# A change to a kernel

A Trainium2 kernel in raw Bass. Each change is traced through the code before it is run; then its result is given, and at the end why.

## The inputs

From the reference program:

~~~python
kernel_name = 'mk_perceiver_d2_seqx_r4_4034c3'
~~~

The reference program's inputs, by name, type and shape:

~~~text
x: float32 [2, 64, 1024]
ctx_4096: float32 [2, 1024, 1024]
L0_xattn_W_lin1: float32 [128, 512]
L0_xattn_b_lin1: float32 [128]
L0_xattn_W_lin2: float32 [128, 512]
L0_xattn_b_lin2: float32 [128]
L0_xattn_W_conv1: float32 [64, 128]
L0_xattn_W_conv2: float32 [128, 128]
L0_xattn_W_conv3: float32 [64, 256]
L0_attn_wq: float32 [1024, 1024]
L0_attn_wk: float32 [1024, 1024]
L0_attn_wv: float32 [1024, 1024]
L0_attn_wo: float32 [1024, 1024]
L0_ffn_W_base: float32 [1024, 1024]
L0_ffn_b_base: float32 [1024]
L0_ffn_W_gate: float32 [8, 1024]
L0_ffn_W_thr: float32 [1024]
L0_ffn_b_thr: float32 [1]
L0_ffn_A_w: float32 [8, 16, 1024]
L0_ffn_B_w: float32 [8, 1024, 16]
L1_xattn_Wq: float32 [1024, 4096]
L1_xattn_Wk: float32 [1024, 512]
L1_xattn_Wv: float32 [1024, 512]
L1_xattn_Wo: float32 [4096, 1024]
L1_attn_wq: float32 [4096, 1024]
L1_attn_wk: float32 [1024, 1024]
L1_attn_wv: float32 [1024, 1024]
L1_attn_wo: float32 [1024, 4096]
L1_ffn_router_weight: float32 [64, 1024]
L1_ffn_router_bias: float32 [64]
L1_ffn_expert_bias: float32 [64, 1024]
~~~

## The kernel

This version passes the check below. Parts that the changes do not touch are left out, as marked.

~~~python
from contextlib import ExitStack
import concourse.bass as bass
from concourse import mybir
F32 = mybir.dt.float32
F16 = mybir.dt.float16
I32 = mybir.dt.int32
U32 = mybir.dt.uint32
ALU = mybir.AluOpType
ACT = mybir.ActivationFunctionType
AX = mybir.AxisListType
P = 128
B, C, N = 2, 64, 1024
NBLK = N // P
METHODS = 4
KW = 10
# ... lines 16 to 20 left out
HALF = BP // 2
# ... lines 22 to 28 left out
KT = N // P
KV = N + C
CHUNK = 4096
SLOTS = 3
CTX_OPEN = 28
ARENA = 19616
H0 = 2
WEIGHTS = (["aq0", "aq1", "ak0", "ak1", "av0", "av1", "ao0", "ao1", "base0", "base1"]
           + [f"xq{i}" for i in range(8)] + ["xk", "xv"] + [f"xo{i}" for i in range(8)]
           + [f"sq{i}" for i in range(8)] + ["sk0", "sk1", "sv0", "sv1"] + [f"so{i}" for i in range(8)])
# ... lines 39 to 45 stand in the diff
KVT = 9
SPLIT_FROM = WEIGHTS.index("base0")
SPLIT = WEIGHTS[SPLIT_FROM:]
PARTS = 4
PART = CHUNK // PARTS
WSCALE = 256.0
def build(nc, a, out):
    ctx = ExitStack()
    with ctx:
        def sb(name, shape, dt):
            return ctx.enter_context(nc.sbuf_tensor(name, shape, dt))
        def sem(name):
            return ctx.enter_context(nc.semaphore(name))
        def dram(name, shape, dt=F32):
            return nc.dram_tensor(name, shape, dt, kind="Internal").ap()
        x = sb("x", [P, N], F32)
        ident = sb("ident", [P, P], F32)
# ... lines 63 to 113 left out
        def place(n, *dims):
            lo = spot[0]
            spot[0] += n
            assert spot[0] <= ARENA, spot[0]
            return arena[:, lo:lo + n]
        def heads(ap, n):
            return ap.rearrange("p (h n) -> p h n", n=n)
# ... lines 121 to 123 left out
        aq, ak, av, rot = place(N), place(N), place(N), place(N)
# ... lines 125 to 128 left out
        wgate = place(KT * GATES).rearrange("p (k n) -> p k n", k=KT)
        lora_b, bbase = place(N), place(N)
        gates, lora, loraT, bthr = place(GATES + 1), place(P), place(P), place(1)
        spot[0] = common
        sq = place(4 * N)
        soT = heads(sq, P)
        xqT = place(4 * N).rearrange("p (b h n) -> p b h n", b=B, h=32)
        sqT = heads(arena[:, common + 4 * N:common + 8 * N], P)
        shared = spot[0]
        vlat = place(512)
        xp = place(2 * KV).rearrange("p (k n) -> p k n", k=2)
# ... lines 140 to 147 stand in the diff
        wroute = place(KT * 64).rearrange("p (k n) -> p k n", k=KT)
        ebias, rbias = place(N), place(64)
        route = place(5 * 64).rearrange("p (k n) -> p k n", k=5)
        rT = place(P)
        xqTs = xqT.rearrange("p b h n -> p (b h n)").bitcast(F16).rearrange("p (z b h n) -> p z b h n", z=2, b=B, h=32)
        vlats = vlat.bitcast(F16).rearrange("p (z n) -> p z n", z=2)
        xpTs = xpT.rearrange("p k t n -> p k (t n)").bitcast(F16).rearrange("p k (z t n) -> p k z t n", z=2, t=KVT)
        soTs = sq.bitcast(F16).rearrange("p (z h n) -> p z h n", z=2, h=32)
        gsum = sb("gsum", [P, 2, 4, 4], F32)
        xsum = sb("xsum", [P, 2, 8], F32)
# ... lines 158 to 183 left out
        hTs = wlin[:].rearrange("p w l n -> p (w l n)").bitcast(F16).rearrange("p (z k n) -> p z k n", z=2, k=KT)
# ... lines 185 to 194 left out
        ps_s = ctx.enter_context(nc.psum_tensor("ps_s", [P, 2, 2, 512], F32))
        ps_pt = ctx.enter_context(nc.psum_tensor("ps_pt", [P, 2, 512], F32))
        ps_o = ctx.enter_context(nc.psum_tensor("ps_o", [P, 512], F32))
        ps_vh = ctx.enter_context(nc.psum_tensor("ps_vh", [P, 512], F32))
# ... lines 199 to 204 left out
        y_ps = (ps_vh[:], ps_f)
        x_bank = (ps_o, ps_vh)
        proj_bank = (ps_o[:], ps_h)
        keys_d = dram("keys_d", (64, P))
        feat_d = [dram(f"feat_d{l}", (P, N)) for l in range(2)]
        sorted_d = [dram(f"sorted_d{r}", (METHODS * N, C)) for r in range(RUNS)]
        names = ("xk_lo xk_hi ctx0_lo ctx0_hi xv_in ctx1_in ctx2_in ctx3_in x_in ident_in coord_in const_in vchain minmax_ready minmax_all pow_ready pow_done ln_ready feat_out0 "
                 "keyT_ps keycol_ready keys_out keyrow_in keyrow_free rank_ready fnT_ps fnT_ev "
                 "fsr_in fsT_ps fsT_ev fc_in fh_ready wp_ps wp_ev c16_ready c32_ready hc_ps hc_ready "
                 "counted key_ready fsp_ready stats_ready ctx_ps ctx_ev "
                 "wp_low xt_ready s_done y_done t_done att_done hrow_ev o_done row_max sub_done exp_done row_sum recip_ready norm_done "
# ... lines 216 to 224 stand in the diff
        slot_in = [sem(f"slot_in{i}") for i in range(SLOTS)]
        ctx_place = {"xk": ring[:, 0, :], "ctx0": ring[:, 2, :], "xv": ring[:, 1, :],
                     "ctx1": vals[:, NBLK:2 * NBLK, :].rearrange("p k n -> p (k n)"),
                     "ctx2": arena[:, fs_off:fs_off + CHUNK], "ctx3": ring[:, 2, :]}
        SPLITS = ["xk", "ctx1", "xv", "ctx2", "ctx3"]
        spare_at = {"xk": hc_off, "xv": mx_off, "ctx1": fsr_off, "ctx2": fsr_off + N, "ctx3": o_off}
# ... lines 231 to 252 left out
        def split_parts(nm):
            c = SPLIT.index(nm)
            if c < SPLIT.index("xo0"):
                lo = high_spot + CHUNK // 2 * (c % 2)
                high = arena[:, lo:lo + CHUNK // 2]
            elif nm == "xo0":
                high = arena[:, 0:CHUNK // 2]
            else:
                high = keysT[:].rearrange("p h n -> p (h n)")[:, CHUNK // 2 * (c % 4):CHUNK // 2 * (c % 4 + 1)]
            slot = ring[:, loads[nm][0], :]
            low = slot.bitcast(F16).rearrange("p (q z n) -> p q z n", q=PARTS, z=2)[:, :, 0, :]
            return high.bitcast(F16).rearrange("p (q n) -> p q n", q=PARTS), low, slot.rearrange("p (q n) -> p q n", q=PARTS)
# ... lines 265 to 292 left out
        def _(sp):
            def first_parts(part):
                for nm in FIRST[0:2]:
                    c = slice(CHUNK // 2 * part, CHUNK // 2 * (part + 1))
                    sp.dma_start(ctx_place[nm][:, c], a["wstream"][stream_row[nm]][:, c]).then_inc(S[f"{nm}_{('lo', 'hi')[part]}"], 16)
            sp.dma_start(coord, a["coords"]).then_inc(S["coord_in"], 16)
            sp.dma_start(x[:], a["x"]).then_inc(S["x_in"], 16)
            sp.dma_start(ident[:], a["ident"]).then_inc(S["ident_in"], 16)
            first_parts(0)
            for dst, src in ((lower[:], "lower"),
# ... lines 303 to 305 left out
                sp.dma_start(dst, a[src]).then_inc(S["const_in"], 16)
# ... lines 307 to 318 left out
            def centres_in(r):
# ... lines 320 to 329 left out
                for t in range(2):
                    for h in range(2):
                        src = feat_d[layer]
# ... lines 333 to 401 left out
        def xt_body(pool, u):
# ... lines 403 to 410 left out
            for f in range(2):
# ... lines 412 to 415 left out
                dst = xt[:, u % 2, :, KW * HALF * f:KW * HALF * (f + 1)].rearrange("p t (n k) -> p t n k", k=KW)
# ... lines 417 to 422 left out
        def _(pool):
# ... lines 424 to 475 left out
            def split_kv(lo, hi):
                for i in range(lo, hi):
                    raw, low, high = kv_tile(i)
                    if i:
                        pool.wait_ge(S["kv_split"], i)
                    nc.gpsimd.tensor_copy(kv_tmp, raw).then_inc(S["kv_hi"], 1)
                    pool.wait_ge(S["kv_hi"], i + 1)
                    nc.gpsimd.tensor_tensor(low, raw, kv_tmp, ALU.subtract).then_inc(S["kv_lo"], 1)
                    pool.wait_ge(S["kv_lo"], i + 1)
                    nc.gpsimd.tensor_copy(high, kv_tmp).then_inc(S["kv_split"], 1)
# ... lines 486 to 532 left out
        def sorted_transposes(pe, r, q):
# ... lines 534 to 542 left out
            for k in range(4):
                src = fsp[r][:, 4 * h + k, 128 * t:128 * t + 128]
# ... lines 545 to 547 left out
        def _(pe):
# ... lines 549 to 593 left out
            def scores(u, par, layer):
# ... lines 595 to 605 left out
                for half in range(2):
# ... lines 607 to 609 left out
                    for g in range(4):
                        for k in range(2):
                            for j in range(4):
# ... lines 613 to 615 left out
                                for hb in range(2):
                                    xs = xt[64 * hb:64 * hb + 64, par, k, TROWS * a:TROWS * (a + 1)]
                                    c0 = 32 * (2 * g + k)
# ... lines 619 to 621 left out
            def values(u, par, layer, i):
# ... lines 623 to 629 left out
                bank = y_bank[i % 2]
                for jj in range(per):
                    a = per * i + jj
                    for hl in range(2):
                        for qd in (0, 2, 1, 3):
                            hb, k = divmod(qd, 2)
# ... lines 636 to 647 left out
            def attend(u, par, layer):
# ... lines 649 to 653 left out
                for g in range(4):
                    for j in range(4):
                        a, c0 = tile_at(layer, g, j), P * g + 32 * j
# ... lines 657 to 734 left out
            norms = [0]
            def transpose_tokens(n):
                for h in range(2):
                    pe.wait_ge(S["hn_ready"], 2 * n + h + 1)
                    for k in range(4):
                        mm = nc.tensor.transpose(ps_pt[:, h, k * P:(k + 1) * P], hn[:, (4 * h + k) * P:(4 * h + k + 1) * P], ident[:])
                    mm.then_inc(S["hT_ps"], 1)
                norms[0] = n
            def token_tiles():
                for k in range(KT):
                    if k % 4 == 0:
                        pe.wait_ge(S["hT_ev"], 2 * min(norms[0], 2) + k // 4 + 1)
# ... lines 747 to 753 stand in the diff
                w = chunk(pe, nm)
                bank = bank_for(nm)
                for k in token_tiles():
                    mm = nc.tensor.matmul(bank, hT[:, k, :], w[:, k, :], start=k == 0, stop=k == KT - 1)
                mm.then_inc(S["proj_ps"], 1)
            def split_terms(nm, stationary, emit):
                c = SPLIT.index(nm)
                high, low, _ = split_parts(nm)
                for part in range(PARTS):
                    pe.wait_ge(S["wide_lo"], PARTS * c + part + 1)
                    emit(part, stationary[0], high[:, part], True)
                    emit(part, stationary[0], low[:, part], True)
                pe.wait_ge(S["hT_lo"], 2 * norms[0])
                for part in range(PARTS):
                    emit(part, stationary[1], high[:, part], False)
            def project_split(nm):
                bank = bank_for(nm)
                pe.wait_ge(S["hT_hi"], 2 * norms[0])
                count = [0]
                def emit(part, l, w, first):
                    for k in range(2 * part, 2 * part + 2):
                        count[0] += 1
                        mm = nc.tensor.matmul(bank, l[:, k, :], w[:, 512 * (k % 2):512 * (k % 2) + 512],
                                              start=count[0] == 1, stop=count[0] == 3 * KT)
# ... lines 778 to 783 stand in the diff
                    mm = nc.tensor.matmul(bank[:, 0:cols], hT[:, k, :], w[:, k, :], start=k == 0, stop=k == KT - 1)
# ... lines 785 to 795 stand in the diff
                mm.then_inc(S["turn_ps"], 1)
            def group_scores(n):
                if n >= 2:
                    pe.wait_ge(S["g_masked"], n - 1)
                bank = ps_s[:, 0, n % 2]
# ... lines 801 to 816 left out
            def group_outputs(n):
                pe.wait_ge(S["g_tev"], n + 1)
                if n >= AGROUPS + 2:
                    pe.wait_ge(S["g_olo"], n - 1 - AGROUPS)
                elif n >= 2:
                    pe.wait_ge(S["g_oev"], n - 1)
                bank = proj_bank[n % 2]
# ... lines 824 to 833 left out
            def output_split(names, j):
                c = SPLIT.index(names[j])
                high, low, _ = split_parts(names[j])
                last = j == len(names) - 1
                for h, k in [(h, k) for h in range(2) for k in range(4)] if last else [(h, k) for k in range(4) for h in range(2)]:
                    pe.wait_ge(S["wide_lo"], PARTS * c + k + 1)
# ... lines 840 to 844 left out
                    if last and (h, k) == (0, 3):
                        mm.then_inc(S["y0_ps"], 1)
                mm.then_inc(S["y_ps"] if last else S["w_used"], 1)
            def output_chunk(names, j, oT):
# ... lines 849 to 853 left out
                for h, k in [(h, k) for h in range(2) for k in range(4)] if last else [(h, k) for k in range(4) for h in range(2)]:
# ... lines 855 to 857 left out
                    if last and (h, k) == (0, 3):
                        mm.then_inc(S["y0_ps"], 1)
                mm.then_inc(S["y_ps"] if last else S["w_used"], 1)
            def groups(lo, hi, names, oT, values):
                per = (hi - lo) // len(names)
                def map_chunk(n):
                    if n >= lo and (n - lo) % per == per - 1:
                        pe.wait_ge(*((S["g_olo"], n + 1 - AGROUPS) if n >= AGROUPS else (S["g_oev"], n + 1)))
# ... lines 866 to 869 left out
                pe.wait_ge(S["proj_ev"], PROJ.index(values) + 1)
# ... lines 871 to 885 left out
            pe.wait_ge(S["turn_ev"], 4)
# ... lines 887 to 890 left out
            for h in range(2):
                pe.wait_ge(S["hT_hi"], 2 * norms[0])
                count = [0]
                def emit(part, l, w, first):
                    for k in range(2 * part, 2 * part + 2):
                        count[0] += 1
                        mm = nc.tensor.matmul(y_ps[h], l[:, k, :], w[:, 512 * (k % 2):512 * (k % 2) + 512],
                                              start=count[0] == 1, stop=False, skip_group_check=True)
                        if count[0] == 3 * KT:
                            mm.then_inc(S["w_used"], 1)
                split_terms(f"base{h}", (hTs[:, 0], hTs[:, 1]), emit)
            pe.wait_ge(S["gate_ready"], 1)
            nc.tensor.transpose(ps_pt[:, 0, 0:P], lora, ident[:]).then_inc(S["gateT_ps"], 1)
            pe.wait_ge(S["gateT_ev"], 1)
            for h in range(2):
                nc.tensor.matmul(y_ps[h], loraT, lora_b[:, 512 * h:512 * h + 512], start=False, stop=True, skip_group_check=True)\
# ... lines 907 to 931 stand in the diff
                if n >= 2:
                    pe.wait_ge(S["t_exp"], n - 1)
                else:
                    pe.wait_ge(S["x_ready"], 2)
                qh, ql = (xqTs[:, z, b, 8 * h + 2 * g:8 * h + 2 * g + 2, :].rearrange("p h n -> p (h n)") for z in range(2))
                for i, (l, part) in enumerate(((qh, 1), (qh, 0), (ql, 1))):
# ... lines 938 to 941 left out
                mm.then_inc(S["t_s"], 1)
            def tail_scores(c):
                if c >= 2:
                    pe.wait_ge(S["tail_ev"], c - 1)
                for n in range(8 * c, 8 * c + 8):
                    b, h, g = n // 16, n // 4 % 4, n % 4
                    qh, ql = (xqTs[:, z, b, 8 * h + 2 * g:8 * h + 2 * g + 2, :].rearrange("p h n -> p (h n)") for z in range(2))
                    for i, (l, part) in enumerate(((qh, 1), (qh, 0), (ql, 1))):
                        lo = 2 * N + 64 * part
                        mm = nc.tensor.matmul(x_bank[c % 2][:, 64 * (n % 8):64 * (n % 8) + 64], l, keys16[:, h, b, lo:lo + 64],
# ... lines 952 to 958 stand in the diff
                    if j == 2 and n >= 2:
                        pe.wait_ge(S["t_olo"], n - 1)
                    for k in range(4 * j, min(4 * j + 4, KVT)):
                        lo, hi = k * P, min(k * P + P, KV)
                        if k == KVT - 1 and n >= XTILES // 2:
                            lo = hi - P
                        dst = ps_pt[:, j, (k % 4) * P:(k % 4 + 1) * P] if j < 2 else x_bank[n % 2][0:hi - lo, P:2 * P]
                        mm = nc.tensor.transpose(dst, xp[:, n % 2, lo:hi], ident[:])
                    mm.then_inc(S["t_t"], 1)
            def x_outputs(n):
                b, h, g = n // 16, n // 4 % 4, n % 4
                hb = slice(h * P, (h + 1) * P)
                pe.wait_ge(S["t_plo"], 3 * n + 3)
                for k in range(KVT):
                    if k < KVT - 1:
                        (vl, vh), (ph, pl) = (vals16[:, NBLK * b + k, 512 * z:512 * z + 512] for z in range(2)), (xpTs[:, n % 2, z, k, :] for z in range(2))
# ... lines 975 to 1007 stand in the diff
            small_product("route", wroute, 64)
            pe.wait_ge(S["route_ready"], 1)
            nc.tensor.transpose(ps_pt[0:64, 0, 0:P], route[:, 4, :], ident[:]).then_inc(S["routeT_ps"], 1)
            pe.wait_ge(S["routeT_ev"], 1)
            for h in range(2):
                mm = nc.tensor.matmul(y_ps[h], rT[0:64, :], ebias[0:64, 512 * h:512 * h + 512], start=True, stop=True)
            mm.then_inc(S["y_ps"], 1)
        @block.scalar
        def _(act):
            for h in range(2):
                act.wait_ge(S["fnT_ps"], h + 1)
                nc.scalar.copy(fn[:, 4 * h:4 * h + 4, :], ps_f.rearrange("p (k c) -> p k c", k=4)).then_inc(S["fnT_ev"], 1)
            def ctx_out(lo, hi):
                for g in range(lo, hi):
                    c, j = divmod(g, 8)
                    act.wait_ge(S["ctx_ps"], g + 1)
                    if j < 4:
                        lo_ = (c // 2) * KV + (c % 2) * 512
                        dst = keysT[:, j, lo_:lo_ + 512]
                    else:
                        dst = vals[:, 4 * c + j - 4, :]
                    if c == 0:
                        nc.scalar.copy(dst, ctx_bank(g)).then_inc(S["ctx_ev"], 1)
                    else:
                        nc.scalar.activation(dst, ctx_bank(g), ACT.Copy, scale=1.0 / WSCALE).then_inc(S["ctx_ev"], 1)
# ... lines 1033 to 1040 left out
            def sorted_out(r, q):
# ... lines 1042 to 1045 left out
                nc.scalar.copy(fs[r % 2][:, t, 5 + 512 * h:5 + 512 * h + 512], sorted_bank(r, q)).then_inc(S["fsT_ev"], 1)
            def high_parts(lo, hi):
                for n in range(lo, hi):
                    nm, k = SPLITS[n // KT], n % KT
                    if k == 0:
                        if nm[0] == "c":
                            act.wait_ge(S[nm + "_in"], 16)
                        act.wait_ge(S["ctx_ps"], 4 if nm == "xk" else 8 if nm == "xv" else 1)
                        if nm == "ctx3":
                            act.wait_ge(S["keyT_ps"], 1)
                        if nm[0] == "x":
                            w = ctx_place[nm]
                            nc.scalar.activation(w, w, ACT.Copy, scale=WSCALE).then_inc(S["scaled"], 1)
                            act.wait_ge(S["scaled"], 1 + (nm == "xv"))
                    if k >= 2:
                        act.wait_ge(S["lo_done"], n - 1)
                    nc.scalar.copy(pair(nm, k)[0], raw_tile(nm, k)).then_inc(S["hi_done"], 1)
            done = 0
            for g in range(CTX_OPEN - 1):
                ctx_out(g, g + 1)
                if g == 4:
                    act.wait_ge(S["keyT_ps"], 1)
                    nc.scalar.copy(keycol, ps_f[0:64, 0:P]).then_inc(S["keycol_ready"], 1)
# ... lines 1069 to 1102 left out
            def exponentials(u):
                act.wait_ge(S["sub_done"], u + 1)
                pr = p_sb[:, u % 2, :, 0:TROWS]
                nc.scalar.activation(pr, pr, ACT.Exp, scale=0.125).then_inc(S["exp_done"], 1)
            def probs_out(u):
# ... lines 1108 to 1110 left out
                nc.scalar.copy(pt_sb, pt_bank).then_inc(S["pt_ev"], 1)
            def rows_out(u):
# ... lines 1113 to 1116 left out
                nc.scalar.copy(h_sb[:, 0:w], h_bank[:, 0:w]).then_inc(S["hrow_ev"], 1)
# ... lines 1118 to 1142 left out
            def tokens_out(n):
                if n < 2 or n == 4:
                    for h in range(2):
                        act.wait_ge(S["hT_ps"], 2 * n + h + 1)
                        nc.scalar.copy(hT[:, 4 * h:4 * h + 4, :], heads(ps_pt[:, h], P)).then_inc(S["hT_ev"], 1)
                if n in (1, 2, 3):
                    for h in range(2):
                        act.wait_ge(S["hT_ps"], 2 * n + h + 1)
                        nc.scalar.copy(hTs[:, 0, 4 * h:4 * h + 4, :], heads(ps_pt[:, h], P)).then_inc(S["hT_hi"], 1)
            def split_high(nm, lo=0, hi=PARTS):
                s, v = loads[nm]
                high, _, raw = split_parts(nm)
# ... lines 1155 to 1158 left out
                for q in range(lo, hi):
                    nc.scalar.activation(high[:, q], raw[:, q], ACT.Copy, scale=WSCALE).then_inc(S["wide_hi"], 1)
            def proj_out(nm, dst, rows=P):
                g = PROJ.index(nm)
                act.wait_ge(S["proj_ps"], g + 1)
                w = dst.shape[-1] if len(dst.shape) == 2 else 512
# ... lines 1165 to 1170 stand in the diff
                    nc.scalar.copy(dst, src).then_inc(S["proj_ev"], 1)
            def turn_out(nm, dst):
                n = TURNS.index(nm)
                act.wait_ge(S["turn_ps"], n + 1)
                src = ps_pt[:, n % 2]
                src = src.rearrange("p (h b n) -> p h b n", h=4, b=B) if len(dst.shape) == 4 else heads(src, P)
                nc.scalar.copy(dst, src).then_inc(S["turn_ev"], 1)
            def group_exp(n, scale):
# ... lines 1179 to 1184 left out
            def group_turn_out(n):
# ... lines 1186 to 1188 left out
                nc.scalar.copy((gpT if n < AGROUPS else spT)[:, n % 2], heads(ps_pt[:, n % 2], P)).then_inc(S["g_tev"], 1)
            def group_out(n):
                act.wait_ge(S["g_pv"], n + 1)
                if n < AGROUPS:
                    q = slice(64 * (n % 2), 64 * (n % 2) + 64)
                    dst = aoT[q, 4 * (n // 2):4 * (n // 2) + 4, :]
                    src = heads(proj_bank[n % 2][q, :], P)
                else:
                    dst = soTs[:, 0, 4 * (n - AGROUPS):4 * (n - AGROUPS) + 4, :]
                    src = heads(proj_bank[n % 2], P)
                nc.scalar.copy(dst, src).then_inc(S["g_oev"], 1)
# ... lines 1200 to 1225 left out
            proj_out("gates", gates[:, 0:GATES])
            act.wait_ge(S["gate_max"], 1)
            nc.scalar.activation(tiny[:, 8:16], gates[:, 128:136], ACT.Exp, bias=tiny[:, 1:2], accum_out=tiny[:, 2:3])
            nc.scalar.activation(tiny[:, 4:5], tiny[:, 3:4], ACT.Exp, scale=-1.0).then_inc(S["gate_exp"], 1)
            split_high("xq0")
            act.wait_ge(S["gateT_ps"], 1)
            nc.scalar.copy(loraT, ps_pt[:, 0, 0:P]).then_inc(S["gateT_ev"], 1)
# ... lines 1233 to 1243 stand in the diff
            def x_exp(n):
# ... lines 1245 to 1250 stand in the diff
                nc.scalar.activation(xp[:, k, N:KV], xtail[:, n, :], ACT.Exp, bias=xsum[:, k, 3:4],
                                     scale=root, accum_out=xsum[:, k, 5:6]).then_inc(S["t_exp"], 1)
            def x_turn_out(n):
                for j in range(3):
                    m = 3 * n + j
                    if j == 0 and n >= 2:
                        act.wait_ge(S["t_pv"], n - 1)
                    act.wait_ge(S["t_t"], m + 1)
                    if j < 2:
                        nc.scalar.copy(xpTs[:, n % 2, 0, 4 * j:4 * j + 4, :], heads(ps_pt[:, j], P)).then_inc(S["t_tev"], 1)
# ... lines 1261 to 1271 stand in the diff
            tail_out(0)
            x_exp(0)
# ... lines 1274 to 1284 stand in the diff
                split_high(f"xo{i}")
            split_high("sq0")
# ... lines 1287 to 1304 stand in the diff
            act.wait_ge(S["route_max"], 1)
            nc.scalar.activation(route[:, 1, :], route[:, 1, :], ACT.Exp, bias=tiny[:, 1:2], accum_out=tiny[:, 2:3])\
                .then_inc(S["route_exp"], 1)
            act.wait_ge(S["routeT_ps"], 1)
            nc.scalar.copy(rT[0:64, :], ps_pt[0:64, 0, 0:P]).then_inc(S["routeT_ev"], 1)
        @block.vector
        def _(dve):
            chain = [0]
            def link(ins):
                chain[0] += 1
                ins.then_inc(S["vchain"], 1)
                dve.wait_ge(S["vchain"], chain[0])
# ... lines 1317 to 1340 left out
            V.tensor_scalar(f0, x[:], small[:, 0:1], small[:, 2:3], ALU.subtract, ALU.mult).then_inc(S["ln_ready"], 1)
# ... lines 1342 to 1362 left out
            for bit in range(9, 0, -1):
                low = (1 << bit) - 1
# ... lines 1365 to 1386 left out
            sv = spread.rearrange("p i m n -> p (i m n)")
# ... lines 1388 to 1480 left out
            def run_output(r):
                layer, b = divmod(r, B)
                O = OUTC[layer]
                if layer:
                    dve.wait_ge(S["fsp_ready"], RUNS if b else 1)
                    raw, dst = arena[:, mxw[r]:mxw[r] + N], f2[b]
# ... lines 1487 to 1573 left out
            def split_low(nm, lo=0, hi=PARTS):
                c = SPLIT.index(nm)
                high, low, raw = split_parts(nm)
# ... lines 1577 to 1585 left out
            def layer_norm(n):
                for h in range(2):
                    c = slice(512 * h, 512 * h + 512)
                    if n:
                        dve.wait_ge(S["y_ps"] if h else S["y0_ps"], n)
                        if n == 1:
                            V.tensor_tensor(x[:, c], x[:, c], y_ps[h], ALU.add).then_inc(S["x_ready"] if h else S["x_half"], 1)
                        else:
                            V.scalar_tensor_tensor(x[:, c], y_ps[h], 1.0 / WSCALE, x[:, c], ALU.mult, ALU.add)\
                                .then_inc(S["x_ready"] if h else S["x_half"], 1)
                        dve.wait_ge(S["x_ready"] if h else S["x_half"], n)
# ... lines 1597 to 1606 left out
            def group_max(n, mask, scale):
# ... lines 1608 to 1617 left out
                V.tensor_scalar(gsum[:, k, 1, :], gsum[:, k, 0, :], -scale, None, ALU.mult).then_inc(S["g_negmax"], 1)
            def group_recip(n):
                dve.wait_ge(S["g_exp"], n + 1)
                V.reciprocal(gsum[:, n % 2, 3, :], gsum[:, n % 2, 2, :]).then_inc(S["g_recip"], 1)
            def group_low(n):
                dve.wait_ge(S["g_oev"], n + 1)
                z = [soTs[:, i, 4 * (n - AGROUPS):4 * (n - AGROUPS) + 4, :] for i in range(2)]
                V.tensor_tensor(z[1], heads(proj_bank[n % 2], P), z[0], ALU.subtract).then_inc(S["g_olo"], 1)
# ... lines 1626 to 1643 left out
            for i, v in enumerate((aq, ak)):
                dve.wait_ge(S["proj_ev"], 2 * i + 2)
# ... lines 1646 to 1653 left out
                V.tensor_tensor(v3, v3, r3, ALU.add).then_inc(S["rope_ready"], 1)
                dve.wait_ge(S["rope_ready"], i + 1)
# ... lines 1656 to 1662 left out
            dve.wait_ge(S["proj_ev"], PROJ.index("gates") + 1)
            link(V.tensor_reduce(tiny[:, 0:1], gates[:, 128:136], AX.X, ALU.max))
            link(V.tensor_scalar(tiny[:, 1:2], tiny[:, 0:1], -1.0, None, ALU.mult))
            V.tensor_tensor(tiny[:, 3:4], gates[:, 136:137], bthr, ALU.add).then_inc(S["gate_max"], 1)
            dve.wait_ge(S["gate_exp"], 1)
# ... lines 1668 to 1670 left out
            link(V.tensor_scalar(tiny[:, 7:8], tiny[:, 7:8], 0.125, None, ALU.mult))
            link(V.tensor_scalar(tiny[:, 8:16], tiny[:, 8:16], tiny[:, 5:6], tiny[:, 7:8], ALU.mult, ALU.subtract))
            link(V.tensor_scalar(tiny[:, 8:16], tiny[:, 8:16], 0.0, None, ALU.max))
            link(V.tensor_reduce(tiny[:, 16:17], tiny[:, 8:16], AX.X, ALU.add))
            link(V.tensor_scalar(tiny[:, 17:18], tiny[:, 16:17], 0.0, None, ALU.is_equal))
            link(V.tensor_tensor(tiny[:, 18:19], tiny[:, 16:17], tiny[:, 17:18], ALU.add))
            link(V.reciprocal(tiny[:, 19:20], tiny[:, 18:19]))
            link(V.tensor_scalar(tiny[:, 24:32], tiny[:, 8:16], tiny[:, 19:20], 2.0 * WSCALE, ALU.mult, ALU.mult))
            V.tensor_tensor(heads(lora, 16), heads(gates[:, 0:128], 16), tiny[:, 24:32].unsqueeze(2).broadcast_to([P, 8, 16]),
                            ALU.mult).then_inc(S["gate_ready"], 1)
# ... lines 1681 to 1707 stand in the diff
                dve.wait_ge(S["t_s"], n + 1)
                link(V.tensor_reduce(xsum[:, k, 0:1], ps_s[:, k].rearrange("p g n -> p (g n)"), AX.X, ALU.max))
                V.tensor_scalar(xsum[:, k, 3:4], xsum[:, k, 0:1], tailmax[:, n:n + 1], -root, ALU.max, ALU.mult)\
                    .then_inc(S["t_max"], 1)
            def tail_max(c):
# ... lines 1713 to 1724 stand in the diff
            for c in range(1, 4):
# ... lines 1726 to 1732 stand in the diff
                    if j < 2:
                        z = [xpTs[:, n % 2, i, 4 * j:4 * j + 4, :] for i in range(2)]
                        src = heads(ps_pt[:, j], P)
                    else:
                        q = slice(64 * (n // 16), 64 * (n // 16) + 64)
                        z = [xpTs[q, n % 2, i, 8, :] for i in range(2)]
                        src = x_bank[n % 2][q, P:2 * P]
                    V.tensor_tensor(z[1], src, z[0], ALU.subtract).then_inc(S["t_plo"], 1)
            def x_low(n):
                b, h, g = n // 16, n // 4 % 4, n % 4
# ... lines 1743 to 1759 stand in the diff
            layer_norm(3)
            tokens_low(3)
            for c in range(SPLIT.index("sq1"), SPLIT.index("so0")):
                split_low(SPLIT[c])
            dve.wait_ge(S["late2_in"], LATE2)
            groups(AGROUPS, AGROUPS + SGROUPS, samebatch, root, [f"so{i}" for i in range(8)])
            layer_norm(4)
            dve.wait_ge(S["proj_ev"], PROJ.index("route") + 1)
            link(V.tensor_tensor(route[:, 1, :], route[:, 0, :], rbias, ALU.add))
            link(V.tensor_reduce(tiny[:, 0:1], route[:, 1, :], AX.X, ALU.max))
            V.tensor_scalar(tiny[:, 1:2], tiny[:, 0:1], -1.0, None, ALU.mult).then_inc(S["route_max"], 1)
# ... lines 1771 to 1778 left out
            dve.wait_ge(S["y_ps"], 5)
# ... lines 1780 to 1856 left out
~~~

## The check

Each version is built for the chip and then run in the instruction-level simulator with its race detector on. The run must end, and the outputs must be finite and agree with the reference within bounds. A version can fail by a data race, a semaphore race, a deadlock, NaN or inf, wrong values, a read of memory that it has not written, or a refusal by the build. The simulator fills memory that was never written with NaN and refuses most reads of bytes that still belong to an earlier tile.

## Change 1, to the kernel above

~~~diff
--- before.py
+++ after.py
@@ -39,7 +39,8 @@
 PROJ = (["aq0", "aq1", "ak0", "ak1", "av0", "av1", "gates"] + [f"xq{i}" for i in range(8)] + ["xk", "xv"]
         + [f"sq{i}" for i in range(8)] + ["sk0", "sk1", "sv0", "sv1", "route"])
 GATES = 128 + 8 + 1
-TURNS = (["aq0", "aq1", "ak0", "ak1"] + [f"xq{i}" for i in range(8)] + [f"sq{i}" for i in range(8)] + ["sk0", "sk1"])
+TURNS = ["aq0", "aq1", "ak0", "ak1"]
+LOWED = [f"xq{i}" for i in range(8)] + ["xk", "xv"]
 AGROUPS = 4
 SGROUPS = 8
 XTILES = 32
@@ -140,8 +141,9 @@
         xpT = place(2 * KVT * P).rearrange("p (k t n) -> p k t n", k=2, t=KVT)
         xtail = heads(place(XTILES * 64), 64)
         tailmax = place(XTILES)
+        xrow = place(2 * P).rearrange("p (k n) -> p k n", k=2)
         spot[0] = shared
-        sk, sv, skT = place(N), place(N), heads(place(N), P)
+        sv, skT = place(N), heads(place(N), P)
         sp_ = place(2 * 512).rearrange("p (k h n) -> p k h n", k=2, h=4)
         spT = place(2 * 512).rearrange("p (k h n) -> p k h n", k=2, h=4)
         samebatch = place(P)
@@ -216,9 +218,9 @@
                  "y_ev pt_ev h_read feat_ready feat_out h3_ps x1_ready x_ready out_done "
                  "late_in late2_in hn_ready hT_ps hT_ev scaled hi_done lo_done w_used proj_ps proj_ev rope_ready turn_ps turn_ev "
                  "g_s g_masked g_max g_negmax g_exp g_recip g_norm g_t g_tev g_pv g_oev tail_ps tail_ev tail_max "
-                 "t_s t_max t_exp t_norm t_t t_tev t_pv t_oev y0_ps y_ps x_half gate_max gate_exp gate_ready gateT_ps gateT_ev "
+                 "t_s t_max t_exp t_t t_tev t_pv t_oev y0_ps y_ps x_half gate_max gate_exp gate_ready gateT_ps gateT_ev "
                  "route_max route_exp route_ready routeT_ps routeT_ev dchain "
-                 "wide_hi wide_lo hT_hi hT_lo t_olo g_olo kv_hi kv_lo kv_split xq_lo lat_lo t_plo t_recip").split()
+                 "wide_hi wide_lo hT_hi hT_lo t_olo g_olo kv_hi kv_lo kv_split proj_lo t_plo t_recip t_row_ev t_ot").split()
         S = {n: sem(n) for n in names}
         scattered = [sem(f"scattered{r}") for r in range(RUNS)]
         g01_in = [sem(f"g01_in{b}") for b in range(B)]
@@ -747,7 +749,9 @@
                     yield k
             def bank_for(nm):
                 g = PROJ.index(nm)
-                if g >= 2:
+                if g >= 2 and PROJ[g - 2] in LOWED:
+                    pe.wait_ge(S["proj_lo"], LOWED.index(PROJ[g - 2]) + 1)
+                elif g >= 2:
                     pe.wait_ge(S["proj_ev"], g - 1)
                 return proj_bank[g % 2]
             def project_tokens(nm):
@@ -778,6 +782,24 @@
                         if count[0] == 3 * KT:
                             mm.then_inc(S["proj_ps"], 1)
                 split_terms(nm, (hTs[:, 0], hTs[:, 1]), emit)
+            def project_turned(nm):
+                bank = bank_for(nm)
+                pe.wait_ge(S["hT_hi"], 2 * norms[0])
+                high, low, _ = split_parts(nm)
+                for d in range(4):
+                    out = bank[:, d * P:(d + 1) * P]
+                    for k in range(KT):
+                        c0 = 512 * (k % 2) + d * P
+                        if d == 0 and k % 2 == 0:
+                            pe.wait_ge(S["wide_lo"], PARTS * SPLIT.index(nm) + k // 2 + 1)
+                        nc.tensor.matmul(out, high[:, k // 2, c0:c0 + P], hTs[:, 0, k, :], start=k == 0, stop=False)
+                        nc.tensor.matmul(out, low[:, k // 2, c0:c0 + P], hTs[:, 0, k, :], start=False, stop=False)
+                    if d == 0:
+                        pe.wait_ge(S["hT_lo"], 2 * norms[0])
+                    for k in range(KT):
+                        c0 = 512 * (k % 2) + d * P
+                        mm = nc.tensor.matmul(out, high[:, k // 2, c0:c0 + P], hTs[:, 1, k, :], start=False, stop=k == KT - 1)
+                mm.then_inc(S["proj_ps"], 1)
             def small_product(nm, w, cols):
                 bank = bank_for(nm)
                 for k in token_tiles():
@@ -785,11 +807,8 @@
                 mm.then_inc(S["proj_ps"], 1)
             def turn(nm, src):
                 n = TURNS.index(nm)
-                pe.wait_ge(S["proj_ev"] if nm[0] != "a" else S["rope_ready"],
-                           PROJ.index(nm) + 1 if nm[0] != "a" else 1 + ("ak" in nm))
-                if nm[:2] == "xq" and int(nm[2:]) >= 2:
-                    pe.wait_ge(S["xq_lo"], int(nm[2:]) - 1)
-                elif n >= 2:
+                pe.wait_ge(S["rope_ready"], 1 + ("ak" in nm))
+                if n >= 2:
                     pe.wait_ge(S["turn_ev"], n - 1)
                 for k in range(4):
                     mm = nc.tensor.transpose(ps_pt[:, n % 2, k * P:(k + 1) * P], src[:, k * P:(k + 1) * P], ident[:])
@@ -907,25 +926,10 @@
                     .then_inc(S["y_ps"] if h else S["y0_ps"], 1)
             transpose_tokens(2)
             for i in range(8):
-                project_split(f"xq{i}")
-                if i:
-                    turn(f"xq{i - 1}", sq[:, 512 * (i - 1):512 * i])
-            turn("xq7", sq[:, 512 * 7:512 * 8])
-            bank = bank_for("xk")
-            high, low, _ = split_parts("xk")
-            for h in range(4):
-                for k in range(KT):
-                    if h == 0:
-                        pe.wait_ge(S["wide_lo"], PARTS * SPLIT.index("xk") + k // 2 + 1)
-                    c0 = 512 * (k % 2) + h * P
-                    wh, wl = high[:, k // 2, c0:c0 + P], low[:, k // 2, c0:c0 + P]
-                    for i, (l, r) in enumerate(((wh, hTs[:, 0, k, :]), (wh, hTs[:, 1, k, :]), (wl, hTs[:, 0, k, :]))):
-                        mm = nc.tensor.matmul(bank[:, h * P:(h + 1) * P], l, r, start=(k, i) == (0, 0), stop=(k, i) == (KT - 1, 2))
-            mm.then_inc(S["proj_ps"], 1)
+                project_turned(f"xq{i}")
+            project_turned("xk")
             project_split("xv")
-            pe.wait_ge(S["proj_ev"], PROJ.index("xv") + 1)
-            pe.wait_ge(S["lat_lo"], 2)
-            pe.wait_ge(S["xq_lo"], 8)
+            pe.wait_ge(S["proj_lo"], len(LOWED))
             pe.wait_ge(S["kv_split"], 32)
             def x_scores(n):
                 b, h, g = n // 16, n // 4 % 4, n % 4
@@ -952,7 +956,7 @@
                                               start=i == 0, stop=i == 2)
                 mm.then_inc(S["tail_ps"], 1)
             def x_turn(n):
-                pe.wait_ge(S["t_norm"], n + 1)
+                pe.wait_ge(S["t_exp"], n + 1)
                 for j in range(3):
                     if n:
                         pe.wait_ge(S["t_plo"], 3 * n - 2 + j)
@@ -975,33 +979,34 @@
                     else:
                         q = slice(64 * b, 64 * b + 64)
                         (vh, vl), (ph, pl) = (vlats[q, z, :] for z in range(2)), (xpTs[q, n % 2, z, k, :] for z in range(2))
-                    for i, (l, r) in enumerate(((vh, ph), (vh, pl), (vl, ph))):
-                        mm = nc.tensor.matmul(x_bank[n % 2][:, 0:P], l[:, hb], r, start=(k, i) == (0, 0), stop=(k, i) == (KVT - 1, 2))
+                    for i, (l, r) in enumerate(((ph, vh), (ph, vl), (pl, vh))):
+                        mm = nc.tensor.matmul(x_bank[n % 2][:, 0:P], l, r[:, hb], start=(k, i) == (0, 0), stop=(k, i) == (KVT - 1, 2))
                 mm.then_inc(S["t_pv"], 1)
             tail_scores(0)
             x_scores(0)
             x_scores(1)
             for c in range(1, 4):
                 tail_scores(c)
-            for n in range(XTILES):
-                x_turn(n)
+            def x_out_turn(n):
+                pe.wait_ge(S["t_row_ev"], n + 1)
+                nc.tensor.transpose(x_bank[n % 2][:, 2 * P:3 * P], xrow[:, n % 2, :], ident[:]).then_inc(S["t_ot"], 1)
+            for n in range(XTILES + 2):
+                if n >= 2:
+                    x_out_turn(n - 2)
+                if n < XTILES:
+                    x_turn(n)
                 if n + 2 < XTILES:
                     x_scores(n + 2)
-                x_outputs(n)
+                if 1 <= n <= XTILES:
+                    x_outputs(n - 1)
             pe.wait_ge(S["t_olo"], XTILES)
             for j in range(8):
                 output_chunk([f"xo{i}" for i in range(8)], j, soT)
             transpose_tokens(3)
-            for i in range(8):
-                project_split(f"sq{i}")
-                if i:
-                    turn(f"sq{i - 1}", sq[:, 512 * (i - 1):512 * i])
-            turn("sq7", sq[:, 512 * 7:512 * 8])
-            for nm in ("sk0", "sk1", "sv0"):
-                project_split(nm)
-            turn("sk0", sk[:, 0:512])
-            turn("sk1", sk[:, 512:N])
-            pe.wait_ge(S["turn_ev"], len(TURNS))
+            for nm in [f"sq{i}" for i in range(8)] + ["sk0", "sk1"]:
+                project_turned(nm)
+            project_split("sv0")
+            pe.wait_ge(S["proj_ev"], PROJ.index("sk1") + 1)
             groups(AGROUPS, AGROUPS + SGROUPS, [f"so{i}" for i in range(8)], soT, "sv1")
             transpose_tokens(4)
             pe.wait_ge(S["late2_in"], LATE2)
@@ -1165,6 +1170,8 @@
                 src = proj_bank[g % 2][0:rows, 0:w]
                 if len(dst.shape) == 4:
                     src = src.rearrange("p (h b n) -> p h b n", h=dst.shape[1], b=dst.shape[2])
+                elif len(dst.shape) == 3:
+                    src = heads(src, dst.shape[2])
                 if nm in SPLIT:
                     nc.scalar.activation(dst, src, ACT.Copy, scale=1.0 / WSCALE).then_inc(S["proj_ev"], 1)
                 else:
@@ -1233,11 +1240,8 @@
             tokens_out(2)
             split_high("xq1")
             for i in range(8):
-                proj_out(f"xq{i}", sq[:, 512 * i:512 * i + 512])
-                if i:
-                    turn_out(f"xq{i - 1}", xqTs[:, 0, :, 4 * (i - 1):4 * i, :].rearrange("p b h n -> p h b n"))
+                proj_out(f"xq{i}", xqTs[:, 0, :, 4 * i:4 * i + 4, :].rearrange("p b h n -> p h b n"))
                 split_high(SPLIT[SPLIT.index("xq0") + i + 2])
-            turn_out("xq7", xqTs[:, 0, :, 28:32, :].rearrange("p b h n -> p h b n"))
             proj_out("xk", keys16[:, :, :, 2 * N + 64:2 * N + 128])
             proj_out("xv", vlats[:, 0, :])
             root = float(P) ** -0.5
@@ -1245,6 +1249,7 @@
                 act.wait_ge(S["t_max"], n + 1)
                 if n >= 2:
                     act.wait_ge(S["t_t"], 3 * n - 3)
+                    act.wait_ge(S["t_recip"], n - 1)
                 k = n % 2
                 nc.scalar.activation(xp[:, k, 0:N], ps_s[:, k].rearrange("p g n -> p (g n)"), ACT.Exp, bias=xsum[:, k, 3:4],
                                      scale=root, accum_out=xsum[:, k, 4:5])
@@ -1261,11 +1266,16 @@
                     else:
                         q = slice(64 * (n // 16), 64 * (n // 16) + 64)
                         nc.scalar.copy(xpTs[q, n % 2, 0, 8, :], x_bank[n % 2][q, P:2 * P]).then_inc(S["t_tev"], 1)
+            def x_rows_out(n):
+                act.wait_ge(S["t_pv"], n + 1)
+                act.wait_ge(S["t_recip"], n + 1)
+                nc.scalar.activation(xrow[:, n % 2, :], x_bank[n % 2][:, 0:P], ACT.Copy, scale=xsum[:, n % 2, 7:8])\
+                    .then_inc(S["t_row_ev"], 1)
             def x_out(n):
                 b, h, g = n // 16, n // 4 % 4, n % 4
-                act.wait_ge(S["t_pv"], n + 1)
+                act.wait_ge(S["t_ot"], n + 1)
                 h0 = 8 * h + 2 * g
-                nc.scalar.copy(soTs[:, 0, h0:h0 + 2, 64 * b:64 * b + 64], heads(x_bank[n % 2][:, 0:P], 64)).then_inc(S["t_oev"], 1)
+                nc.scalar.copy(soTs[:, 0, h0:h0 + 2, 64 * b:64 * b + 64], heads(x_bank[n % 2][:, 2 * P:3 * P], 64)).then_inc(S["t_oev"], 1)
             def tail_out(c):
                 act.wait_ge(S["tail_ps"], c + 1)
                 nc.scalar.copy(xtail[:, 8 * c:8 * c + 8, :], heads(x_bank[c % 2][:], 64)).then_inc(S["tail_ev"], 1)
@@ -1274,11 +1284,15 @@
             for c in range(1, 4):
                 tail_out(c)
             act.wait_ge(S["tail_ev"], 4)
-            for n in range(XTILES):
-                x_turn_out(n)
+            for n in range(XTILES + 2):
+                if n >= 2:
+                    x_out(n - 2)
                 if n + 1 < XTILES:
                     x_exp(n + 1)
-                x_out(n)
+                if n < XTILES:
+                    x_turn_out(n)
+                if 1 <= n <= XTILES:
+                    x_rows_out(n - 1)
                 if 4 <= n < 4 + PARTS:
                     split_high("xo0", n - 4, n - 3)
             for i in range(1, 8):
@@ -1287,18 +1301,13 @@
             tokens_out(3)
             split_high("sq1")
             for i in range(8):
-                proj_out(f"sq{i}", sq[:, 512 * i:512 * i + 512])
-                if i:
-                    turn_out(f"sq{i - 1}", sqT[:, 4 * (i - 1):4 * i, :])
+                proj_out(f"sq{i}", sqT[:, 4 * i:4 * i + 4, :])
                 split_high(SPLIT[SPLIT.index("sq0") + i + 2])
-            turn_out("sq7", sqT[:, 28:32, :])
-            proj_out("sk0", sk[:, 0:512])
+            proj_out("sk0", skT[:, 0:4, :])
             split_high("sv0")
-            proj_out("sk1", sk[:, 512:N])
+            proj_out("sk1", skT[:, 4:8, :])
             split_high("sv1")
             proj_out("sv0", sv[:, 0:512])
-            turn_out("sk0", skT[:, 0:4, :])
-            turn_out("sk1", skT[:, 4:8, :])
             groups(AGROUPS, AGROUPS + SGROUPS, root, "sv1", sv[:, 512:N], [f"so{i}" for i in range(8)])
             tokens_out(4)
             proj_out("route", route[:, 0, :])
@@ -1681,27 +1690,27 @@
             split_low("xq0")
             layer_norm(2)
             tokens_low(2)
-            def x_query_low(i):
-                n = TURNS.index(f"xq{i}")
-                dve.wait_ge(S["turn_ev"], n + 1)
-                z = [xqTs[:, j, :, 4 * i:4 * i + 4, :].rearrange("p b h n -> p h b n") for j in range(2)]
-                V.tensor_tensor(z[1], ps_pt[:, n % 2].rearrange("p (h b n) -> p h b n", h=4, b=B), z[0], ALU.subtract)\
-                    .then_inc(S["xq_lo"], 1)
-            def latents_low(nm):
+            def project_low(nm):
                 g = PROJ.index(nm)
                 dve.wait_ge(S["proj_ev"], g + 1)
+                src = proj_bank[g % 2].rearrange("p (h b n) -> p h b n", h=4, b=B)
                 if nm == "xk":
                     z = [keys16[:, :, :, lo:lo + 64] for lo in (2 * N + 64, 2 * N)]
-                    src = proj_bank[g % 2].rearrange("p (h b n) -> p h b n", h=4, b=B)
+                elif nm == "xv":
+                    z, src = [vlats[:, j, :] for j in range(2)], proj_bank[g % 2]
                 else:
-                    z, src = [vlats[:, j, :] for j in range(2)], proj_bank[g % 2]
-                V.scalar_tensor_tensor(z[1], src, 1.0 / WSCALE, z[0], ALU.mult, ALU.subtract).then_inc(S["lat_lo"], 1)
+                    i = int(nm[2:])
+                    z = [xqTs[:, j, :, 4 * i:4 * i + 4, :].rearrange("p b h n -> p h b n") for j in range(2)]
+                if nm != "xv":
+                    V.scalar_tensor_tensor(z[1][:, :, 0], src[:, :, 0], 1.0 / WSCALE, z[0][:, :, 0], ALU.mult, ALU.subtract)
+                    z, src = [v[:, :, 1] for v in z], src[:, :, 1]
+                V.scalar_tensor_tensor(z[1], src, 1.0 / WSCALE, z[0], ALU.mult, ALU.subtract).then_inc(S["proj_lo"], 1)
             split_low("xq1")
             for i in range(8):
+                project_low(f"xq{i}")
                 split_low(SPLIT[SPLIT.index("xq0") + i + 2])
-                x_query_low(i)
-            latents_low("xk")
-            latents_low("xv")
+            project_low("xk")
+            project_low("xv")
             root = float(P) ** -0.5
             def x_max(n):
                 k = n % 2
@@ -1713,12 +1722,13 @@
                 dve.wait_ge(S["tail_ev"], c + 1)
                 V.tensor_reduce(tailmax[:, 8 * c:8 * c + 8], xtail[:, 8 * c:8 * c + 8, :], AX.X, ALU.max)\
                     .then_inc(S["tail_max"], 1)
-            def x_norm(n):
+            def x_recip(n):
                 k = n % 2
                 dve.wait_ge(S["t_exp"], n + 1)
                 link(V.tensor_tensor(xsum[:, k, 6:7], xsum[:, k, 4:5], xsum[:, k, 5:6], ALU.add))
-                link(V.reciprocal(xsum[:, k, 7:8], xsum[:, k, 6:7]))
-                V.tensor_scalar(xp[:, k, :], xp[:, k, :], xsum[:, k, 7:8], None, ALU.mult).then_inc(S["t_norm"], 1)
+                if n >= 2:
+                    dve.wait_ge(S["t_row_ev"], n - 1)
+                V.reciprocal(xsum[:, k, 7:8], xsum[:, k, 6:7]).then_inc(S["t_recip"], 1)
             tail_max(0)
             dve.wait_ge(S["tail_max"], 1)
             x_max(0)
@@ -1726,7 +1736,6 @@
                 tail_max(c)
             dve.wait_ge(S["tail_max"], 4)
             x_max(1)
-            x_norm(0)
             def x_probs_low(n):
                 for j in range(3):
                     dve.wait_ge(S["t_tev"], 3 * n + j + 1)
@@ -1743,17 +1752,17 @@
                 h0 = 8 * h + 2 * g
                 dve.wait_ge(S["t_oev"], n + 1)
                 z = [soTs[:, i, h0:h0 + 2, 64 * b:64 * b + 64] for i in range(2)]
-                V.tensor_tensor(z[1], heads(x_bank[n % 2][:, 0:P], 64), z[0], ALU.subtract).then_inc(S["t_olo"], 1)
-            x_probs_low(0)
-            for n in range(1, XTILES):
-                x_norm(n)
-                if n + 1 < XTILES:
-                    x_max(n + 1)
-                x_probs_low(n)
-                x_low(n - 1)
+                V.tensor_tensor(z[1], heads(x_bank[n % 2][:, 2 * P:3 * P], 64), z[0], ALU.subtract).then_inc(S["t_olo"], 1)
+            for n in range(XTILES + 2):
+                if n >= 2:
+                    x_low(n - 2)
+                if n < XTILES:
+                    x_recip(n)
+                    x_probs_low(n)
+                if n + 2 < XTILES:
+                    x_max(n + 2)
                 if 8 <= n < 8 + PARTS:
                     split_low("xo0", n - 8, n - 7)
-            x_low(XTILES - 1)
             for i in range(1, 8):
                 split_low(f"xo{i}")
             split_low("sq0")
~~~

### Trace

1. Inventory, in diff order.
 - TURNS shrinks to four names, and LOWED (xq0..7, xk, xv) is new.
 - Arena: `xrow` (256 columns) is added after `tailmax`. `sk` goes, so later names move down by 1024.
 - Semaphores: t_norm, xq_lo and lat_lo go. proj_lo, t_row_ev and t_ot arrive.
 - `bank_for` waits on proj_lo for LOWED banks. `project_turned` is new. `turn` is reduced.
 - PE: xq, xk, sq and sk use `project_turned`. `x_turn` waits on t_exp instead of t_norm. `x_outputs` swaps its operands. `x_out_turn` is added and the loop is skewed.
 - ACT: `proj_out` takes a 3-D dst, `x_exp` waits on t_recip, `x_rows_out` is new, and `x_out` reads columns 2P:3P.
 - DVE: `project_low`, `x_recip`, and a new loop order.

2. Arena. From `shared` the cross phase is 512 + 2176 + 2304 + 2048 + 32 + 256 = 7328 columns, formerly 7072. The other branch was 1024·3 + 1024·2 + 128 + 512 + 1024 + 64 + 320 + 128 = 7296 and is now 6272. `shared` is common + 8192, so common must be at most 4096. The lines that fix `common` are left out, so no total can be formed.

3. The move puts `samebatch` at offset 4096..4224, inside xpT (2688..4992), where it used to lie in xtail. Does its DMA wait for the last xpT read? The SP lines that issue the late2 loads are left out, so this stays open and carries no weight.

4. `project_turned`: lhsT is `high[:, k // 2, c0:c0 + P]` and rhs is `hTs[:, 0, k, :]`, so each d gives [dim, token] in 128 columns. Each d starts with start=k==0. Does that clear an earlier d? The Trainium skill's PSUM page says that the start flag clears written-bits and not data. Group d ends before d+1 starts, so its finished sums stay.

5. Projection banks. For xq2, g=9, PROJ[7]=xq0, so the wait is proj_lo >= 1. For sq0, g=17, PROJ[15]=xk, so it is proj_lo >= 9. For sq2, g=19, it is proj_ev >= 18, which is sq0's copy. For the xq chunks and xk, `project_low` splits b into two DVE instructions and increments on the second. The DVE queue is FIFO, and the next PE write waits for that increment. The dst `xqTs ... "p b h n -> p h b n"` has shape (128,4,2,64), matching the four-dimensional branch of `proj_out`. Every xq bank is released by a reader that has finished.

6. ps_pt after the removed turns. `transpose_tokens(2)` fills it, and ACT and DVE read it. `project_turned` waits for hT_hi >= 4 and hT_lo >= 4, so both readers finish before `x_turn(0)`. For the same-batch phase the values are 6 and 6.

7. Steady cross loop, n=5. PE runs x_out_turn(3), x_turn(5), x_scores(7), x_outputs(4). x_out_turn(3) waits t_row_ev >= 4. x_turn(5) at j=2 waits t_olo >= 4, meaning x_low(3), which needs x_out(3), which needs t_ot >= 4, issued just before. ACT runs x_out(3) first and DVE x_low(3) first, so there is no cycle. At n=32 and n=33 only x_out_turn(30), x_outputs(31) and x_out_turn(31) remain.

8. xsum and xrow. `x_exp(n)` waits t_recip >= n-1 before rewriting sums 4 and 5. `x_recip(n)` waits t_row_ev >= n-1 before rewriting column 7. `x_rows_out(n)` rewrites xrow half n%2 after ACT has passed t_ot >= n-1 in x_out(n-2). The operand swap gives [query, dim] rows, so a per-partition scale suits it, and scaling after the product is the same algebra.

9. Now the first trip, where t_norm was removed. `x_turn(0)` at j=2 writes `x_bank[n % 2][0:hi - lo, P:2 * P]`, that is ps_o columns 128..255 on partitions 0..63. What last used ps_o? `tail_scores(2)` wrote all 512 columns of x_bank[0], and `tail_out(2)` on ACT reads them with `heads(x_bank[c % 2][:], 64)`.

10. Which waits does PE pass before that write? tail_scores(2) waits tail_ev >= 1 and tail_scores(3) waits tail_ev >= 2, so tail_out(1) is done. x_turn(0) waits t_exp >= 1. t_plo is under `if n` and t_olo under n >= 2, so neither applies.

11. Does t_exp >= 1 imply tail_out(2)? ACT issues `tail_out(0)`, `x_exp(0)`, then `for c in range(1, 4): tail_out(c)`. The single t_exp increment of x_exp(0) comes before tail_out(1), so it does not cover tail_out(2). Formerly t_norm >= 1 came from x_norm(0), placed on DVE after `dve.wait_ge(S["tail_max"], 4)`, and tail_max(3) needs tail_ev >= 4. That wait covered every tail_out, and it left with t_norm.

12. Another path? x_scores(2), waiting on t_exp >= 1, comes later and proves no more. The 24 matmuls of tail_scores(3) and eight transposes to ps_pt only take time. The PE write and the ACT read are unordered on one bank and quadrants, with overlapping columns. The PSUM page of the Trainium skill makes any such TensorE write and ScalarE read a collision if they happen at the same time.

13. Bank 1 at n=1: x_turn(1) waits t_exp >= 2, and x_exp(1) follows `act.wait_ge(S["tail_ev"], 4)`. That pair is ordered, so only n=0 is exposed.

14. Same-batch start: groups read sqT and skT after proj_ev >= 27, which is sk1 and all before it. ps_pt is free by step 6. Nothing fails in the printed lines.

15. Weighing: the missing order between x_turn(0)'s third transpose and tail_out(2) holds on every schedule, though the time between may hide its effect on values. A detector that follows semaphore order should report a data race on ps_o. The arena total and the late2 DMA remain unseen and rank behind it.

Verdict before the run: it fails with a data race (chance of passing: 12 in 100).

### Result

The version failed with a data race.

~~~text
PsumBankConflict: PSUM bank conflict (core 0): PE WRITE(ps_o) and the earlier Activation READ(ps_o) both use PSUM bank 6, partitions 0-31, and nothing orders them: the earlier instruction is Activation instruction #768 and engine PE is only synchronized with Activation instructions through #767.
Prior Instruction I-14140 : ACT TensorCopy wait:S[tail_ps]>=3 out=[dt.float32@arena_set+16256:[[19616, 128], [1, 512]]] in=[dt.float32@ps_o_set:[[512, 128], [1, 512]]]  update:S[tail_ev]++1
Current Instruction I-8849 :  PE Matmult out=[dt.float32@ps_o_set+128:[[512, 64], [1, 128]]] in=[dt.float32@ident_set:[[128, 128], [1, 128]], dt.float32@arena_set+11776:[[19616, 128], [1, 64]]] start_tensor_calc=True stop_tensor_calc=True is_transpose=True tile_size=(128, 64) tile_position=(0, 0)  update:S[t_t]++1
~~~

## Trying a fix

Steps 9 to 12 found this. The Activation read waiting `tail_ps`>=3, instruction #768, is `tail_out(2)`; the PE write at `ps_o_set+128` updating `t_t` is `x_turn(0)`'s third transpose. PE is synchronized only through #767. One `tail_ev` wait before the loop restores the order.

~~~diff
--- before.py
+++ after.py
@@ -988,4 +988,5 @@
             for c in range(1, 4):
                 tail_scores(c)
+            pe.wait_ge(S["tail_ev"], 4)
             def x_out_turn(n):
                 pe.wait_ge(S["t_row_ev"], n + 1)
~~~

`tail_ev` reaches 4 only after all four `tail_out` copies, so both `x_bank` banks are free before `x_turn(0)`. No deadlock arises: `tail_scores(3)` is already issued, and `x_exp(0)` needs only the first tail maximum and scores. The skewed loop's waits check out through n=33. What remains is the moved `samebatch`, whose load is left out and could race with reads of `xpT`, a fault the first message would have hidden. Chance of passing: 77 in 100.

The patched version passed the check.

The run confirms that waiting for `tail_ev` >= 4 cures the race; the patched version was not run on a chip. Only `tail_out(2)` had to be covered, so >= 3 would do: the patch gives up overlap of `tail_out(3)` with PE's writes in `x_turn(0)`, as the old `t_norm` chain did. The cause's "third transpose" is wrong: it is the ninth, alone in the third group (j = 2). The feared `samebatch` race was not reported.

## Why change 1 failed

A wait covers only what its semaphore's increment comes after. By the Trainium skill's PSUM page a TensorE write and a ScalarE read of one bank and quadrant at once raise an error and the read mostly returns wrong data, so a chip run would go wrong if they overlapped in time. The lost protection was `x_norm(0)`, which DVE issued after `dve.wait_ge(S["tail_max"], 4)`.

The trace in hindsight. The prediction of a data race was right. Step 11 decided it, and steps 9, 10 and 12 hold with it. One detail is false: step 15 calls the write `x_turn(0)`'s "third transpose", but it is the ninth, after the eight that step 12 counts.

Step 2's open total is settled by the printed addresses. The transpose reads `xp` at 11776, which is its column 1024, so `xp` starts at 10752 and `shared` is 10240. The cross phase ends at 10240 + 7328 = 17568, under 19616. Step 3's doubt about `samebatch` rested on left-out SP lines; the patched version leaves that placement alone and passes.

To carry over. When a wait is moved from the last stage of a chain to an earlier one, list everything the old semaphore implied on the engines behind it, and check the first trip, where guards such as `if n` skip the other waits, for a buffer, such as a PSUM bank, that the previous phase may still be reading or writing.
